# Moving attention operand loads and stack clearing from the constants block into the layer-0 expert block, with a dedicated zero tile, and re-slotting the attention shift stage

A Trainium2 kernel in raw Bass, reviewed for correctness before it was run.

## The reference

~~~python
import numpy as np
import jax
import jax.numpy as jnp
def _softmax(x, axis=-1):
    return jax.nn.softmax(x, axis=axis)
def _gelu(x):
    return jax.nn.gelu(x, approximate=True)
def _silu(x):
    return jax.nn.silu(x)
def _sigmoid(x):
    return jax.nn.sigmoid(x)
def _layernorm(x, axis=-1, eps=1e-05):
    m = jnp.mean(x, axis=axis, keepdims=True)
    v = jnp.var(x, axis=axis, keepdims=True)
    return (x - m) / jnp.sqrt(v + eps)
def _scatter_add(tgt, idx, src, axis=0):
    return tgt.at[idx].add(src)
def _segment_sum(src, seg, n):
    return jax.ops.segment_sum(src, seg, n)
kernel_name = 'mk_recurrent_d2_jaxref_r8_ad037d'
def setup_inputs(seed: int=0):
    np.random.seed(seed)
    _w = jnp.asarray
    def _L0_attn_setup():
        import jax, jax.numpy as jnp
        import numpy as np
        import math
        N_EMBD = 128
        N_HEAD = 16
        HEAD = N_EMBD // N_HEAD
        LAMBDA_INIT = 0.8 - 0.6 * math.exp(-0.3 * (4 - 1))
        EPS = 1e-05
        key = jax.random.key(seed)
        ks = jax.random.split(key, 12)
        s = 1.0 / math.sqrt(N_EMBD)
        inp = {'x': jax.random.normal(ks[0], (2, 256, N_EMBD), dtype=jnp.float32), 'q1_w': jax.random.normal(ks[1], (N_EMBD, N_EMBD), dtype=jnp.float32) * s, 'q2_w': jax.random.normal(ks[2], (N_EMBD, N_EMBD), dtype=jnp.float32) * s, 'k1_w': jax.random.normal(ks[3], (N_EMBD, N_EMBD), dtype=jnp.float32) * s, 'k2_w': jax.random.normal(ks[4], (N_EMBD, N_EMBD), dtype=jnp.float32) * s, 'v_w': jax.random.normal(ks[5], (N_EMBD, 2 * N_EMBD), dtype=jnp.float32) * s, 'c_w': jax.random.normal(ks[6], (2 * N_EMBD, N_EMBD), dtype=jnp.float32) * (1.0 / math.sqrt(2 * N_EMBD)), 'lambda_q1': jax.random.normal(ks[7], (N_HEAD, HEAD), dtype=jnp.float32) * 0.1, 'lambda_k1': jax.random.normal(ks[8], (N_HEAD, HEAD), dtype=jnp.float32) * 0.1, 'lambda_q2': jax.random.normal(ks[9], (N_HEAD, HEAD), dtype=jnp.float32) * 0.1, 'lambda_k2': jax.random.normal(ks[10], (N_HEAD, HEAD), dtype=jnp.float32) * 0.1}
        return inp
    _L0_attn_in = _L0_attn_setup()
    def _L0_ffn_setup():
        import math
        import jax, jax.numpy as jnp
        import numpy as np
        B, S, D, H, E, K = (4, 256, 128, 512, 8, 2)
        CAPACITY_RATIO = 1.05
        key = jax.random.key(seed)
        k0, k1, k2, k3 = jax.random.split(key, 4)
        x = jax.random.normal(k0, (B, S, D), jnp.float32)
        Wg = jax.random.normal(k1, (D, E), jnp.float32) * 0.02
        W1 = jax.random.normal(k2, (E, D, H), jnp.float32) * 0.02
        b1 = jnp.zeros((E, H), jnp.float32)
        W2 = jax.random.normal(k3, (E, H, D), jnp.float32) * 0.02
        b2 = jnp.zeros((E, D), jnp.float32)
        return {'x': x, 'Wg': Wg, 'W1': W1, 'b1': b1, 'W2': W2, 'b2': b2}
    _L0_ffn_in = _L0_ffn_setup()
    def _L1_attn_setup():
        import jax, jax.numpy as jnp
        import numpy as np
        EMBED_DIM = 128
        NUM_HEADS = 16
        HEAD_DIM = EMBED_DIM // NUM_HEADS
        WINDOW = 128
        key = jax.random.key(seed)
        ks = jax.random.split(key, 9)
        B, T, C = (1, 256, EMBED_DIM)
        s = 1.0 / np.sqrt(C)
        inp = {'x': jax.random.normal(ks[0], (B, T, C), dtype=jnp.float32), 'wq': jax.random.normal(ks[1], (C, C), dtype=jnp.float32) * s, 'bq': jnp.zeros((C,), dtype=jnp.float32), 'wk': jax.random.normal(ks[2], (C, C), dtype=jnp.float32) * s, 'bk': jnp.zeros((C,), dtype=jnp.float32), 'wv': jax.random.normal(ks[3], (C, C), dtype=jnp.float32) * s, 'bv': jnp.zeros((C,), dtype=jnp.float32), 'wo': jax.random.normal(ks[4], (C, C), dtype=jnp.float32) * s, 'bo': jnp.zeros((C,), dtype=jnp.float32)}
        return inp
    _L1_attn_in = _L1_attn_setup()
    def _L1_ffn_setup():
        import jax, jax.numpy as jnp
        import numpy as np
        B, S, H = (4, 256, 128)
        D_FF = 4 * H
        NUM_EXPERTS = 8
        TOP_K = 2
        key = jax.random.key(seed)
        ks = jax.random.split(key, 6)
        scale = 0.02
        return {'hidden_states': jax.random.normal(ks[0], (B, S, H), dtype=jnp.float32), 'w_router': jax.random.normal(ks[1], (NUM_EXPERTS, H), dtype=jnp.float32) * scale, 'w1': jax.random.normal(ks[2], (NUM_EXPERTS, D_FF, H), dtype=jnp.float32) * scale, 'b1': jnp.zeros((NUM_EXPERTS, D_FF), dtype=jnp.float32), 'w2': jax.random.normal(ks[3], (NUM_EXPERTS, H, D_FF), dtype=jnp.float32) * scale, 'b2': jnp.zeros((NUM_EXPERTS, H), dtype=jnp.float32)}
    _L1_ffn_in = _L1_ffn_setup()
    _d = {'L0_attn_x': _L0_attn_in['x'], 'L0_attn_q1_w': _L0_attn_in['q1_w'], 'L0_attn_q2_w': _L0_attn_in['q2_w'], 'L0_attn_k1_w': _L0_attn_in['k1_w'], 'L0_attn_k2_w': _L0_attn_in['k2_w'], 'L0_attn_v_w': _L0_attn_in['v_w'], 'L0_attn_c_w': _L0_attn_in['c_w'], 'L0_attn_lambda_q1': _L0_attn_in['lambda_q1'], 'L0_attn_lambda_k1': _L0_attn_in['lambda_k1'], 'L0_attn_lambda_q2': _L0_attn_in['lambda_q2'], 'L0_attn_lambda_k2': _L0_attn_in['lambda_k2'], 'L0_ffn_Wg': _L0_ffn_in['Wg'], 'L0_ffn_W1': _L0_ffn_in['W1'], 'L0_ffn_b1': _L0_ffn_in['b1'], 'L0_ffn_W2': _L0_ffn_in['W2'], 'L0_ffn_b2': _L0_ffn_in['b2'], 'L1_attn_wq': _L1_attn_in['wq'], 'L1_attn_bq': _L1_attn_in['bq'], 'L1_attn_wk': _L1_attn_in['wk'], 'L1_attn_bk': _L1_attn_in['bk'], 'L1_attn_wv': _L1_attn_in['wv'], 'L1_attn_bv': _L1_attn_in['bv'], 'L1_attn_wo': _L1_attn_in['wo'], 'L1_attn_bo': _L1_attn_in['bo'], 'L1_ffn_w_router': _L1_ffn_in['w_router'], 'L1_ffn_w1': _L1_ffn_in['w1'], 'L1_ffn_b1': _L1_ffn_in['b1'], 'L1_ffn_w2': _L1_ffn_in['w2'], 'L1_ffn_b2': _L1_ffn_in['b2']}
    _x0 = _d['L0_attn_x']
    _d['L0_attn_x'] = jax.random.normal(jax.random.fold_in(jax.random.key(seed), 1), (16, 256, 128), dtype=_x0.dtype)
    del _x0
    return _d
def reference(L0_attn_x, L0_attn_q1_w, L0_attn_q2_w, L0_attn_k1_w, L0_attn_k2_w, L0_attn_v_w, L0_attn_c_w, L0_attn_lambda_q1, L0_attn_lambda_k1, L0_attn_lambda_q2, L0_attn_lambda_k2, L0_ffn_Wg, L0_ffn_W1, L0_ffn_b1, L0_ffn_W2, L0_ffn_b2, L1_attn_wq, L1_attn_bq, L1_attn_wk, L1_attn_bk, L1_attn_wv, L1_attn_bv, L1_attn_wo, L1_attn_bo, L1_ffn_w_router, L1_ffn_w1, L1_ffn_b1, L1_ffn_w2, L1_ffn_b2):
    def _L0_attn_ref(x, q1_w, q2_w, k1_w, k2_w, v_w, c_w, lambda_q1, lambda_k1, lambda_q2, lambda_k2):
        import jax, jax.numpy as jnp
        import numpy as np
        import math
        N_EMBD = 128
        N_HEAD = 16
        HEAD = N_EMBD // N_HEAD
        LAMBDA_INIT = 0.8 - 0.6 * math.exp(-0.3 * (4 - 1))
        EPS = 1e-05
        B, T, C = x.shape
        H, hs = (N_HEAD, HEAD)
        def heads(w, d):
            return (x @ w).reshape(B, T, H, d).transpose(0, 2, 1, 3)
        q1 = heads(q1_w, hs)
        q2 = heads(q2_w, hs)
        k1 = heads(k1_w, hs)
        k2 = heads(k2_w, hs)
        v = heads(v_w, 2 * hs)
        scale = 1.0 / math.sqrt(hs)
        causal = jnp.tril(jnp.ones((T, T), dtype=bool))
        neg = jnp.float32(-jnp.inf)
        att1 = jnp.einsum('bhqd,bhkd->bhqk', q1, k1) * scale
        att2 = jnp.einsum('bhqd,bhkd->bhqk', q2, k2) * scale
        att1 = jax.nn.softmax(jnp.where(causal, att1, neg), axis=-1)
        att2 = jax.nn.softmax(jnp.where(causal, att2, neg), axis=-1)
        lam1 = jnp.exp(jnp.sum(lambda_q1 * lambda_k1, axis=-1))
        lam2 = jnp.exp(jnp.sum(lambda_q2 * lambda_k2, axis=-1))
        lam = (lam1 - lam2 + LAMBDA_INIT)[None, :, None, None]
        att = att1 - lam * att2
        y = jnp.einsum('bhqk,bhkd->bhqd', att, v)
        mu = jnp.mean(y, axis=-1, keepdims=True)
        var = jnp.mean(jnp.square(y - mu), axis=-1, keepdims=True)
        y = (y - mu) / jnp.sqrt(var + EPS)
        y = y * (1.0 - LAMBDA_INIT)
        y = y.transpose(0, 2, 1, 3).reshape(B, T, 2 * C)
        return y @ c_w
    def _L0_ffn_ref(x, Wg, W1, b1, W2, b2):
        import math
        import jax, jax.numpy as jnp
        import numpy as np
        B, S, D, H, E, K = (4, 256, 128, 512, 8, 2)
        CAPACITY_RATIO = 1.05
        b, s, d = x.shape
        e = Wg.shape[1]
        n = b * s
        cap = int(math.ceil(n * K / e * CAPACITY_RATIO))
        xf = x.reshape(n, d)
        probs = jax.nn.softmax(xf @ Wg, axis=-1)
        topv, topi = jax.lax.top_k(probs, K)
        gates = topv / jnp.sum(topv, axis=-1, keepdims=True)
        eidx = topi.reshape(-1)
        oh = jax.nn.one_hot(eidx, e, dtype=jnp.int32)
        pos = jnp.sum(jnp.cumsum(oh, axis=0) * oh, axis=-1) - 1
        keep = pos < cap
        dest = jnp.where(keep, eidx * cap + pos, e * cap)
        xr = jnp.repeat(xf, K, axis=0)
        buf = jnp.zeros((e * cap + 1, d), x.dtype).at[dest].set(xr)
        expert_in = buf[:e * cap].reshape(e, cap, d)
        h = jax.nn.gelu(jnp.einsum('ecd,edh->ech', expert_in, W1) + b1[:, None, :])
        y = jnp.einsum('ech,ehd->ecd', h, W2) + b2[:, None, :]
        yf = jnp.concatenate([y.reshape(e * cap, d), jnp.zeros((1, d), y.dtype)], axis=0)
        gathered = yf[dest]
        w = (gates.reshape(-1) * keep.astype(gates.dtype))[:, None]
        out = (gathered * w).reshape(n, K, d).sum(axis=1).reshape(b, s, d)
        return out
    def _L1_attn_ref(x, wq, bq, wk, bk, wv, bv, wo, bo):
        import jax, jax.numpy as jnp
        import numpy as np
        EMBED_DIM = 128
        NUM_HEADS = 16
        HEAD_DIM = EMBED_DIM // NUM_HEADS
        WINDOW = 128
        B, T, C = x.shape
        H, D, W = (NUM_HEADS, HEAD_DIM, WINDOW)
        def proj(w, b):
            return (x @ w.T + b).reshape(B, T, H, D).transpose(0, 2, 1, 3)
        q = proj(wq, bq)
        k = proj(wk, bk)
        v = proj(wv, bv)
        idx = jnp.arange(T)[:, None] + jnp.arange(W)[None, :] - (W - 1)
        valid = idx >= 0
        idxc = jnp.clip(idx, 0, T - 1)
        kw = k[:, :, idxc]
        vw = v[:, :, idxc] * valid[None, None, :, :, None]
        scores = jnp.einsum('bhtd,bhtwd->bhtw', q, kw)
        scores = jnp.where(valid[None, None], scores, 0.0) / np.sqrt(D)
        attn = jax.nn.softmax(scores, axis=-1)
        ctx = jnp.einsum('bhtw,bhtwd->bhtd', attn, vw)
        out = ctx.transpose(0, 2, 1, 3).reshape(B, T, C)
        return out @ wo.T + bo
    def _L1_ffn_ref(hidden_states, w_router, w1, b1, w2, b2):
        import jax, jax.numpy as jnp
        import numpy as np
        B, S, H = (4, 256, 128)
        D_FF = 4 * H
        NUM_EXPERTS = 8
        TOP_K = 2
        Bc, Sc, Hc = hidden_states.shape
        E = w_router.shape[0]
        dtype = hidden_states.dtype
        router_logits = jnp.einsum('bsh,eh->bse', hidden_states, w_router)
        topk_values, topk_indices = jax.lax.top_k(router_logits, TOP_K)
        topk_weights = jax.nn.softmax(topk_values.astype(jnp.float32), axis=-1).astype(dtype)
        combine = jnp.sum(jax.nn.one_hot(topk_indices, E, dtype=dtype) * topk_weights[..., None], axis=-2)
        flat = hidden_states.reshape(-1, Hc)
        cw = combine.reshape(-1, E)
        mixed = jnp.zeros_like(flat)
        for e in range(E):
            h1 = jax.nn.gelu(flat @ w1[e].T + b1[e], approximate=False)
            mixed = mixed + cw[:, e:e + 1] * (h1 @ w2[e].T + b2[e])
        return mixed.reshape(Bc, Sc, Hc)
    x = L0_attn_x
    xn = _layernorm(x, axis=-1)
    s = _L0_attn_ref(xn, L0_attn_q1_w, L0_attn_q2_w, L0_attn_k1_w, L0_attn_k2_w, L0_attn_v_w, L0_attn_c_w, L0_attn_lambda_q1, L0_attn_lambda_k1, L0_attn_lambda_q2, L0_attn_lambda_k2)
    g = _silu(_L0_ffn_ref(xn, L0_ffn_Wg, L0_ffn_W1, L0_ffn_b1, L0_ffn_W2, L0_ffn_b2))
    x = x + s * g
    xn = _layernorm(x, axis=-1)
    s = _L1_attn_ref(xn, L1_attn_wq, L1_attn_bq, L1_attn_wk, L1_attn_bk, L1_attn_wv, L1_attn_bv, L1_attn_wo, L1_attn_bo)
    g = _silu(_L1_ffn_ref(xn, L1_ffn_w_router, L1_ffn_w1, L1_ffn_b1, L1_ffn_w2, L1_ffn_b2))
    x = x + s * g
    return x
_drawn_inputs = setup_inputs
def setup_inputs(seed=0):
    import zlib
    import numpy as np
    out = dict(_drawn_inputs(seed))
    spreads = {'L0_ffn_b1': (0.0, 0.8),
     'L0_ffn_b2': (0.0, 0.518),
     'L1_attn_bq': (0.0, 0.8),
     'L1_attn_bk': (0.0, 2.0),
     'L1_attn_bv': (0.0, 0.8),
     'L1_attn_bo': (0.0, 2.0),
     'L1_ffn_b1': (0.0, 0.8),
     'L1_ffn_b2': (0.0, 0.8)}
    factors = {'L0_attn_q1_w': 3.797,
     'L0_attn_q2_w': 6.199,
     'L0_attn_k1_w': 3.77,
     'L0_attn_k2_w': 6.173,
     'L0_attn_v_w': 3.144,
     'L0_attn_c_w': 3.125,
     'L0_attn_lambda_q1': 8.0,
     'L0_attn_lambda_k1': 8.0,
     'L0_attn_lambda_q2': 8.0,
     'L0_attn_lambda_k2': 8.0,
     'L0_ffn_Wg': 3.59,
     'L0_ffn_W1': 6.743,
     'L0_ffn_W2': 6.125,
     'L1_attn_wq': 8.0,
     'L1_attn_wk': 8.0,
     'L1_attn_wv': 8.0,
     'L1_attn_wo': 7.347,
     'L1_ffn_w_router': 7.532,
     'L1_ffn_w1': 8.0,
     'L1_ffn_w2': 8.0}
    for name, (base, spread) in spreads.items():
        noise = np.random.default_rng([zlib.crc32(name.encode()), seed]).standard_normal(out[name].shape)
        drawn = base * np.exp(spread * noise) if base else spread * noise
        out[name] = jnp.asarray(drawn.astype(out[name].dtype))
    for name, factor in factors.items():
        out[name] = (out[name] * factor).astype(out[name].dtype)
    return out
~~~

## The kernel before

This version passed the check below.

Parts that the change does not touch are left out, as marked.

~~~python
from contextlib import ExitStack
import math
import concourse.bass as bass
from concourse import mybir
ALU = mybir.AluOpType
ACT = mybir.ActivationFunctionType
AX = mybir.AxisListType
F32 = mybir.dt.float32
BF16 = mybir.dt.bfloat16
I32 = mybir.dt.int32
U32 = mybir.dt.uint32
P = 128
BATCH, SEQ, C = 16, 256, 128
NTOK = BATCH * SEQ
NT = NTOK // P
QB = SEQ // P
HEADS = 16
HD = C // HEADS
EXPERTS, HIDDEN, TOPK = 8, 512, 2
HB = HIDDEN // P
CAP = int(math.ceil(NTOK * TOPK / EXPERTS * 1.05))
LAMBDA_INIT = 0.8 - 0.6 * math.exp(-0.3 * (4 - 1))
EPS = 1e-5
SCALE = 1.0 / math.sqrt(HD)
MASKED = -1.0e30
BELOW = -3.0e38
TILES = NTOK * TOPK // P + EXPERTS
Q_PIECE = (0, 0, 0, 1, 1, 2)
K_PIECE = (0, 1, 2, 0, 1, 0)
RUNS = ((0, 3), (3, 2), (5, 1))
SHIFT_ROW = len(Q_PIECE) * HD
NPIECE = 3
class Resident:
    pass
def build_constants(nc, R, D):
    with ExitStack() as ctx:
        sb = lambda name, shape, dt=F32: ctx.enter_context(nc.sbuf_tensor(f"const_{name}", shape, dt))
        lam4, lam_sum, lam_row_t = sb("lam4", [1, 4, C]), sb("lam_sum", [1, 2, HEADS]), sb("lam_row", [1, HEADS])
        ones_bf, zeros_bf = sb("ones_bf", [NPIECE, HEADS * SEQ], BF16), sb("zeros_bf", [NPIECE, HEADS * SEQ], BF16)
        m32 = sb("m32", [P, 4, P])
        loads = ctx.enter_context(nc.semaphore("const_loads"))
        lam_loads = ctx.enter_context(nc.semaphore("lam_loads"))
        filled = ctx.enter_context(nc.semaphore("const_filled"))
        cut = ctx.enter_context(nc.semaphore("const_cut"))
        lam_chain = ctx.enter_context(nc.semaphore("lam_chain"))
        lam_exp = ctx.enter_context(nc.semaphore("lam_exp"))
        lam_row = ctx.enter_context(nc.semaphore("lam_row"))
        lam_spread = ctx.enter_context(nc.semaphore("lam_spread"))
        ones_rows = ctx.enter_context(nc.semaphore("ones_rows"))
        zero_tile_ready = ctx.enter_context(nc.semaphore("zero_tile_ready"))
        block = ctx.enter_context(nc.Block())
        n_loads = [0]
        @block.sync
        def _(sp):
            def load(dst, src):
                n_loads[0] += 1
                sp.dma_start(dst, src).then_inc(loads, 16)
            for t, name in enumerate(("L0_attn_lambda_q1", "L0_attn_lambda_k1", "L0_attn_lambda_q2", "L0_attn_lambda_k2")):
                sp.dma_start(lam4[0:1, t, :], D[name]).then_inc(lam_loads, 16)
            for c in range(4):
                load(R.x[:, c * 8:(c + 1) * 8, :], D["L0_attn_x"].rearrange("(t p) d -> p t d", p=P)[:, c * 8:(c + 1) * 8, :])
            for t, name in enumerate(("L0_attn_q1_w", "L0_attn_k1_w", "L0_attn_q2_w", "L0_attn_k2_w")):
                load(R.wqk[0][:, t, :], D[name])
            load(R.wv[0][:], D["L0_attn_v_w"])
            load(R.wo[0][:], D["L0_attn_c_w"].rearrange("(b p) d -> p b d", p=P))
            load(R.wqk[1][:, 0, :], D["L1_attn_wq"])
            load(R.wqk[1][:, 1, :], D["L1_attn_wk"])
            load(R.wv[1][:], D["L1_attn_wv"])
            load(R.wo[1][:, 0, :], D["L1_attn_wo"])
            load(R.bqk[:, 0:1], D["L1_attn_bq"])
            load(R.bqk[:, 1:2], D["L1_attn_bk"])
            load(R.bv[:], D["L1_attn_bv"])
            load(R.bo[:], D["L1_attn_bo"])
            load(R.wr[0][:], D["L0_ffn_Wg"])
            load(R.wr[1][:], D["L1_ffn_w_router"])
            sp.wait_ge(ones_rows, 1)
            for par in range(2):
                for t in (1, 3):
                    load(R.stack[par][SHIFT_ROW:SHIFT_ROW + NPIECE, t, :, :], ones_bf[:].rearrange("p (h t) -> p h t", h=HEADS))
            load(D["zeros"], zeros_bf[:])
            sp.wait_ge(zero_tile_ready, 1)
            load(D["list_in"].rearrange("(j p) c -> p j c", p=P), R.xn[:, 0:1, :].broadcast_to([P, TILES, C]))
            sp.wait_ge(loads, 16 * n_loads[0])
        @block.gpsimd
        def _(pool):
            nc.gpsimd.memset(R.xn[:, 0, :], 0.0).then_inc(zero_tile_ready, 1)
            nc.gpsimd.memset(R.ident[:], 0.0).then_inc(filled, 1)
            nc.gpsimd.memset(R.ones[:], 1.0).then_inc(filled, 1)
            nc.gpsimd.memset(R.before[:], 1.0).then_inc(filled, 1)
            nc.gpsimd.memset(m32[:], 0.0).then_inc(filled, 1)
            pool.wait_ge(filled, 4)
            nc.gpsimd.affine_select(out=R.ident[:], in_=R.ident[:], compare_op=ALU.not_equal, fill=1.0, base=0,
                                    pattern=[[-1, P]], channel_multiplier=1).then_inc(cut, 1)
            nc.gpsimd.affine_select(out=R.before[:], in_=R.before[:], compare_op=ALU.is_gt, fill=0.0, base=0,
                                    pattern=[[1, P]], channel_multiplier=-1).then_inc(cut, 1)
            nc.gpsimd.affine_select(out=m32[:, 0, :], in_=m32[:, 0, :], compare_op=ALU.is_ge, fill=MASKED, base=0,
                                    pattern=[[-1, P]], channel_multiplier=1).then_inc(cut, 1)
            nc.gpsimd.affine_select(out=m32[:, 1, :], in_=m32[:, 1, :], compare_op=ALU.is_ge, fill=MASKED, base=0,
# ... lines 99 to 101 left out
            nc.gpsimd.affine_select(out=m32[:, 3, :], in_=m32[:, 3, :], compare_op=ALU.is_gt, fill=MASKED, base=0,
                                    pattern=[[-1, P]], channel_multiplier=1).then_inc(cut, 1)
            pool.wait_ge(cut, 6)
            nc.gpsimd.tensor_copy(R.ident_bf[:], R.ident[:])
            D0q, D0k, Wq, Wk = (m32[:, i, :] for i in range(4))
# ... lines 107 to 110 left out
                nc.gpsimd.tensor_copy(R.mask_late_q[:, j, 0:P], Wq)
                nc.gpsimd.tensor_copy(R.mask_late_q[:, j, P:2 * P], D0q)
                nc.gpsimd.tensor_copy(R.mask_early_k[:, j, 0:P], D0k)
                nc.gpsimd.tensor_copy(R.mask_early_k[:, j, P:2 * P], Wk)
            for e in range(EXPERTS):
                nc.gpsimd.memset(R.rank[:, e:e + 1], float(EXPERTS - e))
            nc.gpsimd.iota(R.starts[:], [[P, TILES]], base=0, channel_multiplier=0, allow_small_or_imprecise_dtypes=True)
            nc.gpsimd.iota(R.outside[:], [[0, 1]], base=P - 1, channel_multiplier=-1, allow_small_or_imprecise_dtypes=True).then_inc(cut, 1)
            pool.wait_ge(cut, 7)
            nc.gpsimd.tensor_scalar(R.no_outside[:], R.outside[:], 0.5, BELOW, ALU.is_lt, ALU.mult)
        @block.vector
        def _(dve):
            nc.vector.memset(zeros_bf[:], 0.0)
            nc.vector.memset(ones_bf[:], 1.0)
            for par in range(2):
                for t in range(4):
                    last = nc.vector.memset(R.stack[par][:, t, :, :], 0.0)
            last.then_inc(ones_rows, 1)
            dve.wait_ge(lam_loads, 16 * 4)
            nc.vector.tensor_tensor(lam4[0:1, 0, :], lam4[0:1, 0, :], lam4[0:1, 1, :], ALU.mult).then_inc(lam_chain, 1)
            nc.vector.tensor_tensor(lam4[0:1, 2, :], lam4[0:1, 2, :], lam4[0:1, 3, :], ALU.mult).then_inc(lam_chain, 1)
            dve.wait_ge(lam_chain, 2)
            for i in range(2):
                nc.vector.tensor_reduce(lam_sum[0:1, i, :], lam4[0:1, 2 * i, :].rearrange("p (h d) -> p h d", d=HD),
                                        AX.X, ALU.add).then_inc(lam_chain, 1)
            dve.wait_ge(lam_exp, 1)
            nc.vector.tensor_tensor(lam_row_t[0:1, :], lam_sum[0:1, 0, :], lam_sum[0:1, 1, :], ALU.subtract).then_inc(lam_chain, 1)
            dve.wait_ge(lam_chain, 5)
            nc.vector.tensor_scalar(lam_row_t[0:1, :], lam_row_t[0:1, :], LAMBDA_INIT, None, ALU.add).then_inc(lam_row, 1)
            dve.wait_ge(lam_spread, 1)
# ... lines 141 to 146 left out
        def _(pe):
            pe.wait_ge(lam_row, 1)
            pe.wait_ge(filled, 4)
            nc.tensor.matmul(R.ps[:, 0, 0:HEADS], R.ones[0:1, :], lam_row_t[0:1, :], start=True, stop=True).then_inc(lam_spread, 1)
def build_layernorm(nc, R, layer):
    CH = 4
    TC = NT // CH
    with ExitStack() as ctx:
        sem = lambda name: ctx.enter_context(nc.semaphore(f"ln{layer}_{name}"))
        sb = lambda name, shape: ctx.enter_context(nc.sbuf_tensor(f"ln{layer}_{name}", shape, F32))
        xn = R.xn
        total = sb("total", [P, NT])
        mean = sb("mean", [P, NT])
# ... lines 160 to 169 left out
        def _(dve):
# ... lines 171 to 175 left out
            def mean_of(c):
                link(nc.vector.tensor_reduce(total[:, cs[c]], R.x[:, cs[c], :], AX.X, ALU.add))
                link(nc.vector.tensor_scalar(mean[:, cs[c]], total[:, cs[c]], 1.0 / C, None, ALU.mult))
                nc.vector.tensor_tensor(xn[:, cs[c], :], R.x[:, cs[c], :], wide(mean[:, cs[c]]), ALU.subtract).then_inc(centred, 1)
            def variance(c):
                dve.wait_ge(squared, c + 1)
                link(nc.vector.tensor_reduce(total[:, cs[c]], sq[:], AX.X, ALU.add))
                nc.vector.tensor_scalar(var[:, cs[c]], total[:, cs[c]], 1.0 / C, EPS, ALU.mult, ALU.add).then_inc(var_ready, 1)
            def scale(c):
                dve.wait_ge(rstd_ready, c + 1)
                nc.vector.tensor_tensor(xn[:, cs[c], :], xn[:, cs[c], :], wide(rstd[:, cs[c]]), ALU.mult).then_inc(xn_ready, 1)
            for c in range(CH):
                mean_of(c)
# ... lines 189 to 193 left out
        def _(act):
            for c in range(CH):
                act.wait_ge(centred, c + 1)
                if c:
                    act.wait_ge(var_ready, c)
                nc.scalar.activation(sq[:], xn[:, cs[c], :], ACT.Square).then_inc(squared, 1)
            for i in range(NT // 4):
                act.wait_ge(turned, i + 1)
                nc.scalar.copy(R.xnT[:, i * 4 * P:(i + 1) * 4 * P], R.ps[:, i % 4, :]).then_inc(evacuated, 1)
        @block.gpsimd
        def _(pool):
            nc.gpsimd.memset(half[:], -0.5).then_inc(half_ready, 1)
            pool.wait_ge(half_ready, 1)
            for c in range(CH):
                pool.wait_ge(var_ready, c + 1)
                nc.gpsimd.tensor_tensor(rstd[:, cs[c]], var[:, cs[c]], half[:], ALU.pow).then_inc(rstd_ready, 1)
        @block.tensor
# ... lines 211 to 218 left out
def build_router(nc, R, layer):
    E = EXPERTS
    with ExitStack() as ctx:
        sem = lambda name: ctx.enter_context(nc.semaphore(f"rt{layer}_{name}"))
        sb = lambda name, shape: ctx.enter_context(nc.sbuf_tensor(f"rt{layer}_{name}", shape, F32))
# ... lines 224 to 251 left out
        def _(pe):
# ... lines 253 to 256 left out
            nc.tensor.matmul(R.ps[:, 1, 0:NT * E], R.before[:], flat(chosen[:]), start=True, stop=True)
            nc.tensor.matmul(R.ps[:, 2, 0:NT * E], R.ones[:], flat(chosen[:]), start=True, stop=True).then_inc(counted, 1)
        @block.scalar
        def _(act):
# ... lines 261 to 263 left out
        def _(dve):
# ... lines 265 to 302 left out
            for k in range(TOPK):
                link(nc.vector.tensor_tensor(picked[:], onehot[k][:], place[:], ALU.mult))
                link(nc.vector.tensor_reduce(top_rank[:], picked[:], AX.X, ALU.add))
                link(nc.vector.tensor_copy(R.slot[:, :, k], top_rank[:]))
            link(nc.vector.tensor_tensor(past[:], R.starts[0:1, :].unsqueeze(2).broadcast_to([1, TILES, E]),
                                         ends[0:1, :].unsqueeze(1).broadcast_to([1, TILES, E]), ALU.is_ge))
            link(nc.vector.tensor_reduce(owner[:], past[:], AX.X, ALU.add))
            link(nc.vector.tensor_scalar(owner[:], owner[:], float(EXPERTS - 1), None, ALU.min))
# ... lines 311 to 320 left out
def build_experts(nc, R, D, layer):
    gelu = ACT.Gelu if layer else ACT.Gelu_apprx_tanh
    W1, W2, B1, B2 = 0, HIDDEN, HIDDEN + HB * C, HIDDEN + HB * C + HB
    WIDTH = B2 + C
    DEPTH = 4
    with ExitStack() as ctx:
        sem = lambda name: ctx.enter_context(nc.semaphore(f"ex{layer}_{name}"))
        sb = lambda name, shape, dt=F32: ctx.enter_context(nc.sbuf_tensor(f"ex{layer}_{name}", shape, dt))
        weights = sb("weights", [P, EXPERTS, WIDTH])
        w = [sb(f"w{q}", [P, WIDTH]) for q in range(DEPTH)]
        rows = [sb(f"rows{q}", [P, C]) for q in range(DEPTH)]
        slots = [[sb(f"slots{q}{k}", [P, 1], U32) for k in range(TOPK)] for q in range(DEPTH)]
        rowsT = [sb(f"rowsT{p}", [P, P]) for p in range(2)]
        hid = [sb(f"hid{p}", [P, HB, P]) for p in range(2)]
        result = [sb(f"result{q}", [P, C]) for q in range(DEPTH)]
        passed = R.passed
        weights_in = sem("weights_in")
        staged = sem("staged")
        scattered = [sem(f"scattered{q}") for q in range(DEPTH)]
        loaded = [sem(f"loaded{q}") for q in range(DEPTH)]
        stored = [sem(f"stored{q}") for q in range(DEPTH)]
        turned, turned_out, up, act_done, down, result_ready = (
            sem(n) for n in ("turned", "turned_out", "up", "act_done", "down", "result_ready"))
        block = ctx.enter_context(nc.Block())
        hid_ps, out_ps, turn_ps = ([R.ps[:, 2 * i + p, :] for p in range(2)] for i in range(3))
        def wait(eng, s, value):
            if not (isinstance(value, int) and value <= 0):
                eng.wait_ge(s, value)
        def lone_wait(eng, s, value):
            if not (isinstance(value, int) and value <= 0):
                eng.wait_ge(s, value)
                eng.sem_inc(passed, 1)
        def dispatch(eng, body):
            body(0)
            with eng.Fori(0, NT // DEPTH - 1) as i:
                body(i + 1)
        def schedule(eng, body):
            for r in range(-3, 1):
                body(0, r)
            for r in range(-3, 1):
                body(1, r)
            with eng.Fori(0, TILES // DEPTH - 3) as i:
                for r in range(-3, 1):
                    body(i + 2, r)
            for j in range(TILES // DEPTH - 1, TILES // DEPTH + 1):
                for r in range(-3, 1):
                    body(j, r)
        def at(j, r, ahead):
            turn, q = j + (r + ahead) // DEPTH, (r + ahead) % DEPTH
            if isinstance(turn, int) and not 0 <= turn < TILES // DEPTH:
                return None
            return turn, q, turn * DEPTH + q
        @block.gpsimd
        def _(pool):
            def body(j):
                for q in range(DEPTH):
                    lone_wait(pool, staged, j * DEPTH + (q + 1))
                    for k in range(TOPK):
                        nc.gpsimd.indirect_dma_start(D["list_in"], bass.IndirectOffsetOnAxis(slots[q][k][:], 0),
                                                     rows[q][:], None).then_inc(scattered[q], 16)
            dispatch(pool, body)
        @block.sync
        def _(sp):
            for e0 in range(0, EXPERTS, 4):
                es = slice(e0, e0 + 4)
                sp.dma_start(weights[:, es, W1:W2], D[f"L{layer}_w1"][es].rearrange("e p h -> p e h")).then_inc(weights_in, 16)
                for hb in range(HB):
                    sp.dma_start(weights[:, es, W2 + hb * C:W2 + (hb + 1) * C],
                                 D[f"L{layer}_w2"][es, hb * P:(hb + 1) * P, :].rearrange("e p d -> p e d")).then_inc(weights_in, 16)
            sp.dma_start(weights[:, :, B1:B2], D[f"L{layer}_b1"].rearrange("e p h -> p e h")).then_inc(weights_in, 16)
            b2 = D[f"L{layer}_ffn_b2"]
            sp.dma_start(weights[:, :, B2:WIDTH], bass.AP(b2.tensor, b2.offset, [[0, P], [C, EXPERTS], [1, C]])).then_inc(weights_in, 16)
            for q in range(DEPTH):
                sp.wait_ge(scattered[q], NT // DEPTH * 16 * TOPK)
            for t in range(2):
                sp.dma_start(rows[t][:], D["list_in"][t * P:(t + 1) * P, :]).then_inc(loaded[t], 16)
            def body(j, r):
                tile = at(j, r, 5)
                if tile:
                    turn, q, t = tile
                    lone_wait(sp, turned, t - (DEPTH - 1))
                    sp.dma_start(rows[q][:], D["list_in"][bass.ds(t * P, P), :]).then_inc(loaded[q], 16)
                tile = at(j, r, -1)
                if tile:
                    turn, q, t = tile
# ... lines 406 to 408 left out
            for q in range(DEPTH):
                sp.wait_ge(stored[q], TILES // DEPTH * 16)
        @block.tensor
        def _(pe):
            def body(j, r):
                tile = at(j, r, 2)
                if tile:
                    turn, q, t = tile
                    lone_wait(pe, loaded[q], turn * 16 + 16)
                    wait(pe, turned_out, t - 1)
                    nc.tensor.transpose(turn_ps[q % 2][:, 0:P], rows[q][:], R.ident[:]).then_inc(turned, 1)
                tile = at(j, r, 1)
                if tile:
# ... lines 422 to 428 left out
                tile = at(j, r, 0)
                if tile:
                    turn, q, t = tile
                    lone_wait(pe, act_done, t + 1)
                    lone_wait(pe, result_ready, t - 1)
                    for hb in range(HB):
                        last = nc.tensor.matmul(out_ps[q % 2][:, 0:C], hid[q % 2][:, hb, :], w[q][:, W2 + hb * C:W2 + (hb + 1) * C],
                                                start=(hb == 0), stop=(hb == HB - 1))
                    last.then_inc(down, 1)
            schedule(pe, body)
        @block.scalar
        def _(act):
            def body(j, r):
                tile = at(j, r, 1)
                if tile:
                    turn, q, t = tile
                    lone_wait(act, down, t - 1)
                    act.wait_ge(up, t + 1)
                    for hb in range(HB):
                        last = nc.scalar.activation(hid[q % 2][:, hb, :], hid_ps[q % 2][:, hb * P:(hb + 1) * P], gelu,
                                                    bias=w[q][:, B1 + hb:B1 + hb + 1])
                    last.then_inc(act_done, 1)
            schedule(act, body)
        @block.vector
        def _(dve):
            def stage(j):
                for q in range(DEPTH):
                    lone_wait(dve, scattered[q], j * (16 * TOPK))
                    nc.vector.tensor_copy(rows[q][:], R.xn[:, bass.ds(j * DEPTH + q, 1), :].rearrange("p o c -> p (o c)"))
                    for k in range(TOPK):
                        last = nc.vector.tensor_copy(slots[q][k][:], R.slot[:, bass.ds(j * DEPTH + q, 1), k])
# ... lines 460 to 478 left out
def build_attention(nc, R, D, layer):
    A = 2 if layer == 0 else 1
    T = 2 * A
    VD = HD * (2 if layer == 0 else 1)
    VW = 32
    STRIPS = P // VW
    DV = HEADS * VD
    DB = DV // P
    UNITS = 6 * A
    BANKS = 2 * UNITS
    GROUPS = 2 * A
    LOADS = (len(RUNS) * 2 + 1) * 16
    LAST = BATCH - 1
    if layer == 0:
        ORDER = (("qk0", 0), ("qk1", 1), ("turn10", 2), ("turn11", 2), ("v", 5),
                 ("turn00", 8), ("turn01", 8), ("shift", 10), ("rows", 11), ("out", 11))
        DIVIDE = {3: 1, 9: 0}
        SIGMOID = 10
        LEAD_SLOTS = 10
        SPLIT = {2: (0,), 3: (1,), 4: (2,)}
    else:
        ORDER = (("qk0", 0), ("qk1", 1), ("turn00", 2), ("turn01", 2), ("v", 3), ("shift", 4), ("rows", 4), ("out", 5))
        DIVIDE = {3: 0}
        SIGMOID = 5
        LEAD_SLOTS = 5
        SPLIT = {1: (0, 1), 2: (2,)}
    SLOT = dict(ORDER)
    NAMES = [n for n, _ in ORDER]
    USES = len(NAMES)
    LEAD = {n: tuple(range(-(-n * UNITS // LEAD_SLOTS), -(-(n + 1) * UNITS // LEAD_SLOTS))) for n in range(LEAD_SLOTS)}
    LAST_LEAD = max(LEAD)
    def has(step, name):
        if not isinstance(step, int):
            return True
        if name.startswith("qk"):
            return step + 2 <= LAST
        if name in ("v", "shift", "maxima"):
            return 0 <= step + 1 <= LAST
        if name in ("rows", "out", "last", f"turn{A - 1}0", f"turn{A - 1}1"):
            return 0 <= step - 1 <= LAST
        return 0 <= step <= LAST
    FIRST_FULL = 2
# ... lines 521 to 525 left out
    with ExitStack() as ctx:
        sem = lambda name: ctx.enter_context(nc.semaphore(f"at{layer}_{name}"))
        def sb(name, shape, dt=F32):
            return ctx.enter_context(nc.sbuf_tensor(f"at{layer}_{name}", shape, dt))
        xb = [sb(f"xb{p}", [P, SEQ]) for p in range(2)]
        whole = sb("whole", [P, T, SEQ])
        pieces = sb("pieces", [P, T, NPIECE, SEQ], BF16)
        v = [sb(f"v{p}", [P, QB, HEADS, VW]) for p in range(2)]
        maxima = sb("maxima", [P, QB, A * HEADS])
# ... lines 535 to 591 left out
        G = [R.ps[:, i, :] for i in range(2)]
        s_bank, t_bank = ([R.ps[:, 2 * u + i, :] for i in range(2)] for u in (1, 2))
        Y = [R.ps[:, 6 + i, :].rearrange("p (f s) -> p f s", f=2) for i in range(2)]
# ... lines 595 to 615 left out
        def _(pool):
            def head_norm(b):
                LINKS = 5 + 2 * 4
                n = [0]
                def link(ins):
                    n[0] += 1
                    ins.then_inc(norm_chain, 1)
                    lone_wait(pool, norm_chain, b * LINKS + n[0])
                y0, y1, sqv = (t[:].rearrange("p q h d -> p (q h) d") for t in (*y, sq))
                wide = lambda a: a.unsqueeze(2).broadcast_to([P, QB * HEADS, VD])
                def add_up(values):
                    w = VD // 2
                    while w:
                        dst = sqv[:, :, 0:w] if w > 1 else stat[:].unsqueeze(2)
                        link(nc.gpsimd.tensor_tensor(dst, values[:, :, 0:w], values[:, :, w:2 * w], ALU.add))
                        values, w = sqv, w // 2
                lone_wait(pool, divided, b * A + A)
                link(nc.gpsimd.tensor_tensor(y0, y0, y1, ALU.subtract))
                add_up(y0)
# ... lines 635 to 641 left out
                nc.gpsimd.tensor_tensor(rstd[:], stat[:], half[:], ALU.pow).then_inc(rstd_ready, 1)
                lone_wait(pool, rstd_ready, b + 1)
                nc.gpsimd.tensor_tensor(out_rows[:].rearrange("p q (h d) -> p (q h) d", d=VD), y0, wide(rstd[:]), ALU.mult).then_inc(rows_ready, 1)
            def fetch_ffn(b):
                nc.gpsimd.tensor_copy(slot[:].rearrange("p (t k) -> p t k", k=TOPK), R.slot[:, bass.ds(b * QB, QB), :]).then_inc(slot_ready, 1)
                lone_wait(pool, slot_ready, b + 1)
                for t in range(QB):
                    for k in range(TOPK):
# ... lines 650 to 652 left out
            def mix_ffn(b):
                lone_wait(pool, gathered, (b + 1) * (16 * QB * TOPK))
                for t in range(QB):
                    for k in range(TOPK):
                        coef = R.gate[:, bass.ds(b * QB + t, 1), k].broadcast_to([P, C])
                        nc.gpsimd.tensor_tensor(chosen_y[t][k][:], chosen_y[t][k][:], coef, ALU.mult).then_inc(mix_chain, 1)
                lone_wait(pool, mix_chain, b * 6 + 4)
                for t in range(QB):
                    nc.gpsimd.tensor_tensor(ffn[:, t, :], chosen_y[t][0][:], chosen_y[t][1][:], ALU.add).then_inc(mix_chain, 1)
                lone_wait(pool, mix_chain, b * 6 + 6)
                pool.sem_inc(ffn_ready, 1)
            def gate(step, b):
                tiles = bass.ds(b * QB, QB)
                lone_wait(pool, g_free, use(step, "out") + 1)
                nc.gpsimd.tensor_tensor(s_rows[:], s_rows[:], ffn[:], ALU.mult).then_inc(times_g, 1)
                lone_wait(pool, silu_ready, b + 1)
                lone_wait(pool, times_g, b * 2 + 1)
                nc.gpsimd.tensor_tensor(s_rows[:], s_rows[:], silu[:], ALU.mult).then_inc(times_g, 1)
                lone_wait(pool, times_g, b * 2 + 2)
                nc.gpsimd.tensor_tensor(R.x[:, tiles, :], R.x[:, tiles, :], s_rows[:], ALU.add).then_inc(gated, 1)
            if layer == 0:
                nc.gpsimd.memset(half[:], -0.5).then_inc(half_ready, 1)
                pool.wait_ge(half_ready, 1)
            for vt in v:
                nc.gpsimd.memset(vt[:], 0.0).then_inc(v_clear, 1)
            pool.wait_ge(v_clear, 2)
            for vt in v:
                nc.gpsimd.memset(vt[:, :, :, VD:VD + 1], 1.0).then_inc(v_ones, 1)
# ... lines 681 to 691 left out
        def _(sp):
# ... lines 693 to 697 left out
            def fill_stack(step, b, r, a):
                lone_wait(sp, pieces_out, b * 16 + 16)
                lone_wait(sp, t_full, step * BANKS if layer else step * BANKS + 12 * (a + 1))
                for tensor, which in enumerate((Q_PIECE, K_PIECE)):
                    for first, n in RUNS:
                        piece = scr[2 * a + tensor, which[first]]
                        src = bass.AP(piece.tensor, piece.offset, [[C * SEQ if tensor else 0, n], [HEADS * SEQ, HD], [1, HEADS * SEQ]])
                        sp.dma_start(stack_of(r, a, tensor)[first * HD:(first + n) * HD].rearrange("r h s -> r (h s)"), src).then_inc(stacked[a], 16)
                sp.dma_start(stack_of(r, a, 0)[SHIFT_ROW:SHIFT_ROW + NPIECE],
                             D["zeros"].rearrange("p (h t) -> p h t", h=HEADS)).then_inc(stacked[a], 16)
            def fill_shift(b, r):
                lone_wait(sp, shift_in, b * (16 * A))
# ... lines 710 to 733 left out
        def _(pe):
# ... lines 735 to 828 left out
            def project_out(step):
                bank = general(step, "out")
                lone_wait(pe, g_free, use(step, "rows") + 1)
                for qb in range(QB):
                    for db in range(DB):
# ... lines 834 to 874 left out
        def _(act):
            act.wait_ge(v_ones, 2)
            def copy_tokens(step, b, p):
                if not isinstance(step, int) or step >= 0:
                    lone_wait(act, g_full, use(step - 1, "v") + 1)
                nc.scalar.copy(xb[p][:], R.xnT[:, bass.ds(b * SEQ, SEQ)]).then_inc(xb_ready, 1)
            def copy_qk(step, b, i):
                if i == 0:
# ... lines 883 to 885 left out
                if layer:
                    nc.scalar.activation(whole[:, i, :], bank[:, 0:SEQ], ACT.Identity, bias=R.bqk[:, i:i + 1])
                    nc.scalar.activation(pieces[:, i, 0, :], bank[:, 0:SEQ], ACT.Identity, bias=R.bqk[:, i:i + 1]).then_inc(g_free, 1)
                else:
                    src = bank.rearrange("p (t s) -> p t s", t=A)
                    nc.scalar.copy(whole[:, A * i:A * i + A, :], src)
                    nc.scalar.copy(pieces[:, A * i:A * i + A, 0, :], src).then_inc(g_free, 1)
            def copy_v(step, p):
                lone_wait(act, weighed, step * (2 * GROUPS))
                act.wait_ge(g_full, use(step, "v") + 1)
                nc.scalar.copy(v[p][:, :, :, 0:VD], bank_of(step, "v")[:, 0:QB * DV].rearrange("p (k h d) -> p k h d", k=QB, d=VD)).then_inc(g_free, 1)
            def exp(b, n):
                if n % 3 == 0:
# ... lines 899 to 902 left out
            def copy_weighed(b, g):
                act.wait_ge(weighed, b * (2 * GROUPS) + 2 * (g + 1))
                nc.scalar.copy(weighed_t[:, g // 2, g % 2, :, :], Y[g % 2]).then_inc(y_free, 1)
            def exp_ffn(b):
                act.wait_ge(ffn_ready, b + 1)
                nc.scalar.activation(silu[:], ffn[:], ACT.Exp, scale=-1.0).then_inc(silu_exp, 1)
            def copy_rows(step):
                act.wait_ge(g_full, use(step, "rows") + 1)
                nc.scalar.copy(yT[:].rearrange("p b s -> p (b s)"), bank_of(step, "rows")[:, 0:DB * SEQ]).then_inc(g_free, 1)
            def copy_turned(step, b, a, qb):
                if qb == 0:
                    lone_wait(act, divided, (b - 1) * A + a + 1)
                act.wait_ge(g_full, use(step, f"turn{a}{qb}") + 1)
                nc.scalar.copy(weighed_q[:, a, qb, :, :], bank_of(step, f"turn{a}{qb}").rearrange("p (h d) -> p h d", d=VW)[:, :, 0:VD + 1]).then_inc(g_free, 1)
            def copy_shift(step, b, p):
                lone_wait(act, shift_out, b * 16)
                act.wait_ge(g_full, use(step, "shift") + 1)
                src = bank_of(step, "shift")[0:A * HEADS, 0:SEQ]
                nc.scalar.copy(shift_t[:], src)
                nc.scalar.copy(shift_p[:, 0, :], src).then_inc(g_free, 1)
                if layer:
                    lone_wait(act, divided, b - 1)
                    nc.scalar.activation(zero_exp[p][:], shift[p][:, 0, :], ACT.Exp, scale=SCALE).then_inc(zero_ready, 1)
            def copy_out(step, b):
                act.wait_ge(g_full, use(step, "out") + 1)
                nc.scalar.copy(s_rows[:], bank_of(step, "out")[:, 0:QB * C].rearrange("p (t c) -> p t c", t=QB)).then_inc(g_free, 1)
            def general_use(step, r, name):
                if name.startswith("qk"):
# ... lines 931 to 959 left out
        def _(dve):
            def split(step, b, part):
                if part == 0:
                    dve.wait_ge(g_free, use(step, "qk1") + 1)
                    nc.vector.tensor_tensor(whole[:], whole[:], pieces[:, :, 0, :], ALU.subtract).then_inc(split_chain, 1)
                elif part == 1:
# ... lines 966 to 979 left out
            def negate(b, p):
                dve.wait_ge(s_free, b * BANKS + BANKS)
                if layer:
                    nc.vector.tensor_scalar(maxima[:, 0, :], maxima[:, 0, :], R.no_outside[:, 0:1], None, ALU.max).then_inc(max_ready, 1)
                    dve.wait_ge(max_ready, b + 1)
                nc.vector.tensor_scalar(shift[p][:], maxima[:], -1.0, None, ALU.mult).then_inc(shift_ready, 1)
            def split_shift(step, b):
                dve.wait_ge(g_free, use(step, "shift") + 1)
                nc.vector.tensor_tensor(shift_r[:], shift_t[:], shift_p[:, 0, :], ALU.subtract).then_inc(shift_chain, 1)
                dve.wait_ge(shift_chain, b * 2 + 1)
# ... lines 990 to 997 left out
            def divide(step, b, p, a):
                LINKS = 3
# ... lines 1000 to 1023 left out
            def body(step, r):
                par = r % 2
                for n in range(UNITS):
                    if has(step, "maxima"):
                        for m in LEAD.get(n, ()):
                            search(step + 1, m)
                        if n == LAST_LEAD:
                            negate(step + 1, 1 - par)
                    if has(step, "shift") and n == SLOT["shift"]:
                        split_shift(step, step + 1)
                    if n in DIVIDE:
                        a = DIVIDE[n]
                        if has(step, f"turn{a}1"):
                            late = a == A - 1
                            divide(step, step - 1 if late else step, 1 - par if late else par, a)
                    if has(step, "qk1"):
                        for part in SPLIT.get(n, ()):
                            split(step, step + 2, part)
# ... lines 1042 to 1044 left out
def build(nc, D):
    D["list_in"] = nc.dram_tensor("list_in", (TILES * P, C), F32).ap()
    D["list_out"] = nc.dram_tensor("list_out", (TILES * P, C), F32).ap()
    D["scratch_pieces"] = nc.dram_tensor("scratch_pieces", (4, NPIECE, C, SEQ), BF16).ap()
    D["scratch_shift"] = nc.dram_tensor("scratch_shift", (2 * HEADS, NPIECE, SEQ), BF16).ap()
    D["zeros"] = nc.dram_tensor("zeros", (NPIECE, HEADS * SEQ), BF16).ap()
    with ExitStack() as ctx:
        def sb(name, shape, dt=F32):
            return ctx.enter_context(nc.sbuf_tensor(name, shape, dt))
        R = Resident()
        R.ps = ctx.enter_context(nc.psum_tensor("ps", [P, 8, 512], F32))
        R.passed = ctx.enter_context(nc.semaphore("passed"))
        R.x = sb("x", [P, NT, C])
        R.xnT = sb("xnT", [P, NTOK])
        R.xn = sb("xn", [P, NT, C])
        R.gate = sb("gate", [P, NT, TOPK])
        R.slot = sb("slot", [P, NT, TOPK], U32)
        R.owner = sb("owner", [1, TILES], I32)
        R.starts = sb("starts", [P, TILES])
        R.wqk = [sb("wqk0", [P, 4, C]), sb("wqk1", [P, 2, C])]
        R.wv = [sb("wv0", [P, 2 * C]), sb("wv1", [P, C])]
        R.wo = [sb("wo0", [P, 2, C]), sb("wo1", [P, 1, C])]
        R.bqk = sb("bqk", [P, 2])
        R.bv = sb("bv", [1, C])
        R.bo = sb("bo", [1, C])
        R.wr = [sb(f"wr{l}", [P, EXPERTS]) for l in range(2)]
        R.rank = sb("rank", [P, EXPERTS])
        R.ident = sb("ident", [P, P])
        R.ident_bf = sb("ident_bf", [P, P], BF16)
        R.ones = sb("ones", [P, P])
        R.before = sb("before", [P, P])
        R.mask_diag_q = sb("mask_diag_q", [P, 4, P], BF16)
# ... lines 1077 to 1081 left out
        R.no_outside = sb("no_outside", [P, 1])
        R.stack = [sb(f"stack{p}", [P, 4, HEADS, SEQ], BF16) for p in range(2)]
        build_constants(nc, R, D)
        for layer in range(2):
# ... lines 1086 to 1089 left out
def kernel(**inputs):
# ... lines 1091 to 1111 left out
    for name, a in laid.items():
        a = _np.ascontiguousarray(a)
        arrays[f"in_{name}"] = a
        D[name] = nc.dram_tensor(f"in_{name}", a.shape, _mybir.dt.from_np(a.dtype), kind="ExternalInput").ap()
    out = nc.dram_tensor("out_dram", (BATCH, SEQ, C), F32, kind="ExternalOutput").ap()
# ... lines 1117 to 1121 left out
~~~

## The change

The change shortens the start-up block so that layernorm and routing can begin sooner. Attention weights, the ones rows, the cleared stacks and the DRAM zero rows are now prepared during layer-0 expert dispatch, with ScalarE doing the fills. The clearing of `list_in` runs in the background from its own zero tile and is awaited only before the first scatter. In attention, layer 0 finishes its maximum search and shift one unit earlier, while layer 1 issues `rows` ahead of `shift`.

~~~diff
--- before.py
+++ after.py
@@ -35,9 +35,8 @@
 def build_constants(nc, R, D):
     with ExitStack() as ctx:
         sb = lambda name, shape, dt=F32: ctx.enter_context(nc.sbuf_tensor(f"const_{name}", shape, dt))
         lam4, lam_sum, lam_row_t = sb("lam4", [1, 4, C]), sb("lam_sum", [1, 2, HEADS]), sb("lam_row", [1, HEADS])
-        ones_bf, zeros_bf = sb("ones_bf", [NPIECE, HEADS * SEQ], BF16), sb("zeros_bf", [NPIECE, HEADS * SEQ], BF16)
         m32 = sb("m32", [P, 4, P])
         loads = ctx.enter_context(nc.semaphore("const_loads"))
         lam_loads = ctx.enter_context(nc.semaphore("lam_loads"))
         filled = ctx.enter_context(nc.semaphore("const_filled"))
@@ -45,9 +44,8 @@
         lam_chain = ctx.enter_context(nc.semaphore("lam_chain"))
         lam_exp = ctx.enter_context(nc.semaphore("lam_exp"))
         lam_row = ctx.enter_context(nc.semaphore("lam_row"))
         lam_spread = ctx.enter_context(nc.semaphore("lam_spread"))
-        ones_rows = ctx.enter_context(nc.semaphore("ones_rows"))
         zero_tile_ready = ctx.enter_context(nc.semaphore("zero_tile_ready"))
         block = ctx.enter_context(nc.Block())
         n_loads = [0]
         @block.sync
@@ -58,33 +56,16 @@
             for t, name in enumerate(("L0_attn_lambda_q1", "L0_attn_lambda_k1", "L0_attn_lambda_q2", "L0_attn_lambda_k2")):
                 sp.dma_start(lam4[0:1, t, :], D[name]).then_inc(lam_loads, 16)
             for c in range(4):
                 load(R.x[:, c * 8:(c + 1) * 8, :], D["L0_attn_x"].rearrange("(t p) d -> p t d", p=P)[:, c * 8:(c + 1) * 8, :])
-            for t, name in enumerate(("L0_attn_q1_w", "L0_attn_k1_w", "L0_attn_q2_w", "L0_attn_k2_w")):
-                load(R.wqk[0][:, t, :], D[name])
-            load(R.wv[0][:], D["L0_attn_v_w"])
-            load(R.wo[0][:], D["L0_attn_c_w"].rearrange("(b p) d -> p b d", p=P))
-            load(R.wqk[1][:, 0, :], D["L1_attn_wq"])
-            load(R.wqk[1][:, 1, :], D["L1_attn_wk"])
-            load(R.wv[1][:], D["L1_attn_wv"])
-            load(R.wo[1][:, 0, :], D["L1_attn_wo"])
-            load(R.bqk[:, 0:1], D["L1_attn_bq"])
-            load(R.bqk[:, 1:2], D["L1_attn_bk"])
-            load(R.bv[:], D["L1_attn_bv"])
-            load(R.bo[:], D["L1_attn_bo"])
             load(R.wr[0][:], D["L0_ffn_Wg"])
             load(R.wr[1][:], D["L1_ffn_w_router"])
-            sp.wait_ge(ones_rows, 1)
-            for par in range(2):
-                for t in (1, 3):
-                    load(R.stack[par][SHIFT_ROW:SHIFT_ROW + NPIECE, t, :, :], ones_bf[:].rearrange("p (h t) -> p h t", h=HEADS))
-            load(D["zeros"], zeros_bf[:])
             sp.wait_ge(zero_tile_ready, 1)
-            load(D["list_in"].rearrange("(j p) c -> p j c", p=P), R.xn[:, 0:1, :].broadcast_to([P, TILES, C]))
+            sp.dma_start(D["list_in"].rearrange("(j p) c -> p j c", p=P), R.zero_tile[:].unsqueeze(1).broadcast_to([P, TILES, C])).then_inc(R.list_clear, 16)
             sp.wait_ge(loads, 16 * n_loads[0])
         @block.gpsimd
         def _(pool):
-            nc.gpsimd.memset(R.xn[:, 0, :], 0.0).then_inc(zero_tile_ready, 1)
+            nc.gpsimd.memset(R.zero_tile[:], 0.0).then_inc(zero_tile_ready, 1)
             nc.gpsimd.memset(R.ident[:], 0.0).then_inc(filled, 1)
             nc.gpsimd.memset(R.ones[:], 1.0).then_inc(filled, 1)
             nc.gpsimd.memset(R.before[:], 1.0).then_inc(filled, 1)
             nc.gpsimd.memset(m32[:], 0.0).then_inc(filled, 1)
@@ -119,14 +100,8 @@
             pool.wait_ge(cut, 7)
             nc.gpsimd.tensor_scalar(R.no_outside[:], R.outside[:], 0.5, BELOW, ALU.is_lt, ALU.mult)
         @block.vector
         def _(dve):
-            nc.vector.memset(zeros_bf[:], 0.0)
-            nc.vector.memset(ones_bf[:], 1.0)
-            for par in range(2):
-                for t in range(4):
-                    last = nc.vector.memset(R.stack[par][:, t, :, :], 0.0)
-            last.then_inc(ones_rows, 1)
             dve.wait_ge(lam_loads, 16 * 4)
             nc.vector.tensor_tensor(lam4[0:1, 0, :], lam4[0:1, 0, :], lam4[0:1, 1, :], ALU.mult).then_inc(lam_chain, 1)
             nc.vector.tensor_tensor(lam4[0:1, 2, :], lam4[0:1, 2, :], lam4[0:1, 3, :], ALU.mult).then_inc(lam_chain, 1)
             dve.wait_ge(lam_chain, 2)
@@ -333,8 +308,11 @@
         rowsT = [sb(f"rowsT{p}", [P, P]) for p in range(2)]
         hid = [sb(f"hid{p}", [P, HB, P]) for p in range(2)]
         result = [sb(f"result{q}", [P, C]) for q in range(DEPTH)]
         passed = R.passed
+        if layer == 0:
+            ones_bf, zeros_bf = sb("ones_bf", [NPIECE, HEADS * SEQ], BF16), sb("zeros_bf", [NPIECE, HEADS * SEQ], BF16)
+            attn_loads, stacks_clear = sem("attn_loads"), sem("stacks_clear")
         weights_in = sem("weights_in")
         staged = sem("staged")
         scattered = [sem(f"scattered{q}") for q in range(DEPTH)]
         loaded = [sem(f"loaded{q}") for q in range(DEPTH)]
@@ -349,8 +327,31 @@
         def lone_wait(eng, s, value):
             if not (isinstance(value, int) and value <= 0):
                 eng.wait_ge(s, value)
                 eng.sem_inc(passed, 1)
+        def load_for_attention(sp):
+            n_loads = [0]
+            def load(dst, src):
+                n_loads[0] += 1
+                sp.dma_start(dst, src).then_inc(attn_loads, 16)
+            for t, name in enumerate(("L0_attn_q1_w", "L0_attn_k1_w", "L0_attn_q2_w", "L0_attn_k2_w")):
+                load(R.wqk[0][:, t, :], D[name])
+            load(R.wv[0][:], D["L0_attn_v_w"])
+            load(R.wo[0][:], D["L0_attn_c_w"].rearrange("(b p) d -> p b d", p=P))
+            load(R.wqk[1][:, 0, :], D["L1_attn_wq"])
+            load(R.wqk[1][:, 1, :], D["L1_attn_wk"])
+            load(R.wv[1][:], D["L1_attn_wv"])
+            load(R.wo[1][:, 0, :], D["L1_attn_wo"])
+            load(R.bqk[:, 0:1], D["L1_attn_bq"])
+            load(R.bqk[:, 1:2], D["L1_attn_bk"])
+            load(R.bv[:], D["L1_attn_bv"])
+            load(R.bo[:], D["L1_attn_bo"])
+            sp.wait_ge(stacks_clear, 1)
+            for par in range(2):
+                for t in (1, 3):
+                    load(R.stack[par][SHIFT_ROW:SHIFT_ROW + NPIECE, t, :, :], ones_bf[:].rearrange("p (h t) -> p h t", h=HEADS))
+            load(D["zeros"], zeros_bf[:])
+            sp.wait_ge(attn_loads, 16 * n_loads[0])
         def dispatch(eng, body):
             body(0)
             with eng.Fori(0, NT // DEPTH - 1) as i:
                 body(i + 1)
@@ -371,8 +372,9 @@
                 return None
             return turn, q, turn * DEPTH + q
         @block.gpsimd
         def _(pool):
+            pool.wait_ge(R.list_clear, 16)
             def body(j):
                 for q in range(DEPTH):
                     lone_wait(pool, staged, j * DEPTH + (q + 1))
                     for k in range(TOPK):
@@ -389,8 +391,10 @@
                                  D[f"L{layer}_w2"][es, hb * P:(hb + 1) * P, :].rearrange("e p d -> p e d")).then_inc(weights_in, 16)
             sp.dma_start(weights[:, :, B1:B2], D[f"L{layer}_b1"].rearrange("e p h -> p e h")).then_inc(weights_in, 16)
             b2 = D[f"L{layer}_ffn_b2"]
             sp.dma_start(weights[:, :, B2:WIDTH], bass.AP(b2.tensor, b2.offset, [[0, P], [C, EXPERTS], [1, C]])).then_inc(weights_in, 16)
+            if layer == 0:
+                load_for_attention(sp)
             for q in range(DEPTH):
                 sp.wait_ge(scattered[q], NT // DEPTH * 16 * TOPK)
             for t in range(2):
                 sp.dma_start(rows[t][:], D["list_in"][t * P:(t + 1) * P, :]).then_inc(loaded[t], 16)
@@ -437,8 +441,17 @@
                     last.then_inc(down, 1)
             schedule(pe, body)
         @block.scalar
         def _(act):
+            if layer == 0:
+                spread = lambda a, shape: a.unsqueeze(1).broadcast_to(shape)
+                nc.scalar.copy(ones_bf[:].rearrange("p (n c) -> p n c", c=C), spread(R.ones[0:NPIECE, :], [NPIECE, HEADS * SEQ // C, C]))
+                nc.scalar.copy(zeros_bf[:].rearrange("p (n c) -> p n c", c=C), spread(R.zero_tile[0:NPIECE, :], [NPIECE, HEADS * SEQ // C, C]))
+                for par in range(2):
+                    for t in range(4):
+                        last = nc.scalar.copy(R.stack[par][:, t, :, :].rearrange("p h (n c) -> p (h n) c", c=C),
+                                              spread(R.zero_tile[:], [P, HEADS * SEQ // C, C]))
+                last.then_inc(stacks_clear, 1)
             def body(j, r):
                 tile = at(j, r, 1)
                 if tile:
                     turn, q, t = tile
@@ -490,15 +503,15 @@
     LOADS = (len(RUNS) * 2 + 1) * 16
     LAST = BATCH - 1
     if layer == 0:
         ORDER = (("qk0", 0), ("qk1", 1), ("turn10", 2), ("turn11", 2), ("v", 5),
-                 ("turn00", 8), ("turn01", 8), ("shift", 10), ("rows", 11), ("out", 11))
+                 ("turn00", 8), ("turn01", 8), ("shift", 9), ("rows", 11), ("out", 11))
         DIVIDE = {3: 1, 9: 0}
         SIGMOID = 10
-        LEAD_SLOTS = 10
+        LEAD_SLOTS = 9
         SPLIT = {2: (0,), 3: (1,), 4: (2,)}
     else:
-        ORDER = (("qk0", 0), ("qk1", 1), ("turn00", 2), ("turn01", 2), ("v", 3), ("shift", 4), ("rows", 4), ("out", 5))
+        ORDER = (("qk0", 0), ("qk1", 1), ("turn00", 2), ("turn01", 2), ("v", 3), ("rows", 4), ("shift", 5), ("out", 5))
         DIVIDE = {3: 0}
         SIGMOID = 5
         LEAD_SLOTS = 5
         SPLIT = {1: (0, 1), 2: (2,)}
@@ -1053,14 +1066,16 @@
             return ctx.enter_context(nc.sbuf_tensor(name, shape, dt))
         R = Resident()
         R.ps = ctx.enter_context(nc.psum_tensor("ps", [P, 8, 512], F32))
         R.passed = ctx.enter_context(nc.semaphore("passed"))
+        R.list_clear = ctx.enter_context(nc.semaphore("list_clear"))
         R.x = sb("x", [P, NT, C])
         R.xnT = sb("xnT", [P, NTOK])
         R.xn = sb("xn", [P, NT, C])
         R.gate = sb("gate", [P, NT, TOPK])
         R.slot = sb("slot", [P, NT, TOPK], U32)
         R.owner = sb("owner", [1, TILES], I32)
+        R.zero_tile = sb("zero_tile", [P, C])
         R.starts = sb("starts", [P, TILES])
         R.wqk = [sb("wqk0", [P, 4, C]), sb("wqk1", [P, 2, C])]
         R.wv = [sb("wv0", [P, 2 * C]), sb("wv1", [P, C])]
         R.wo = [sb("wo0", [P, 2, C]), sb("wo1", [P, 1, C])]
~~~

## The check

The check is the build for the chip, then a run in the instruction-level simulator with its race detector on. The run must end, and the outputs must be finite and agree with the reference within bounds. The ways it can end:

A. it passes
B. a data race: two accesses to the same memory (SBUF, PSUM or DRAM) that nothing orders, a PSUM bank conflict among them
C. a semaphore race: a wait that different increments can meet, or an increment or clear that is not ordered with a wait and can change what the wait sees
D. deadlock or hang: instructions wait on each other for ever, whether the build finds the cycle, the simulator stops, or the run times out
E. NaN or inf turns up in an output or on the way
F. wrong values: finite, but they differ from the reference by more than the check allows
G. a read of memory that was never written or still holds another tile's data, or an access out of bounds
H. the build refuses the kernel: no space, an operand or instruction that the hardware rules do not allow, or a check of the builder such as low-precision accumulation
I. the chip stops the program with an error

## The review, before the run

**Clearing of `list_in`.** The DMA now reads `R.zero_tile`, is issued after `sp.wait_ge(zero_tile_ready, 1)`, and increments `R.list_clear` by 16. It may outlive the constants block. Its source is resident and never rewritten, and its semaphore is resident too, so nothing it uses can be recycled. Layernorm and router do not touch `list_in`. Pool executes `pool.wait_ge(R.list_clear, 16)` before any scatter. SP reads the list only after all four `scattered[q]` reach 8·16·2 = 256, which orders those reads behind the clear as well. In layer 1 the wait is already met.

**Counts.** The constants block now has 4 + 2 = 6 counted loads, and SP waits for 96. `load_for_attention` issues 4 + 10 weight and bias loads, 4 ones-row loads and 1 store of zeros. That is 19 DMAs, and SP waits for 304 before moving on. `ones_bf` and `zeros_bf` therefore cannot be freed while being read. `weights_in` is untouched.

**ScalarE fills.** There are two 4096-element copies and eight stack copies, and only the last increments `stacks_clear`. The file already relies on in-order completion here: `copy_qk` writes `whole`, then signals on the `pieces` copy. The shapes agree: 16·256/128 = 32, so source and destination are both [P, 32, 128] or [3, 32, 128]. The split-and-merge rearrange has the same form as `"p q (h d) -> p (q h) d"` in use elsewhere. Zero and one are exact in bf16. These copies wait for nothing, so SP cannot hang on `stacks_clear`.

**First readers of the moved operands.** `wqk`, `wv`, `wo`, the biases, the stacks and `D["zeros"]` are attention operands. SP's final wait and the block boundary precede attention. `wr` and `x` stay in the constants block, where layernorm and router need them.

**SBUF space.** Expert tiles were 36,992 + 18,496 + 2,048 + 32 + 1,024 + 4,096 + 2,048 = 64,736 bytes per partition. The two bf16 tiles add 16,384 even though they have three rows, giving 81,120. Residents come to about 129.5 kB, of which the stacks are 65,536; four 1 KiB masks are assumed because some declarations are not shown. The sum is about 210.6 kB. The Trainium skill's SBUF page gives about 208 KiB usable, or 212,992 bytes. It fits with roughly 2 kB left.

**Layer 0 slots.** `LEAD_SLOTS = 9` over 12 units gives (0,1), 2, 3, (4,5), 6, 7, (8,9), 10, 11, so every unit is covered once. The last search and `negate` fall at n = 8, and `shift` at 9. DVE at n = 9 runs `split_shift` and then `divide` for a = 0. Both wait on ScalarE copies that do not depend on that divide. Lead 6 moves from n = 5 to n = 4, so its stack wait must be keyed by lead number; that code is not shown.

**Layer 1 order.** `rows` becomes use 5 and `shift` use 6 of eight, so they swap banks. `project_out` waits for `use(step, "rows") + 1`, which still means that `yT` has been copied. At step −1 the uses are qk0, qk1, v, shift. Parity taken from the name's position would put v and shift on one bank. `bank_of(step, ...)` takes the step, which points to parity from the running count and gives 0,1,0,1. The full-step base of 2 + 4 + 4 + 8 = 18 is even.

**Deadlock in layer 1.** `shift` now sits in the last unit, so next-batch scores must not be issued before it. The `"last"` entry in `has` shows the final weighing lagging into the next step, which suggests that scores do not run ahead. `rows` needs the divide at unit 3 and nothing from `shift`. `copy_shift` waits for `divided` ≥ b − 1 = step, which that divide reaches. `shift[p]` is rewritten two steps later, behind `split_shift`.

**Numerics.** No arithmetic changes.

The place that deserves the least trust is the layer-1 re-ordering, because its bank and wait helpers are partly hidden. The SBUF margin comes next.

A 77%, B 6%, C 2%, D 5%, E 1%, F 2%, G 1%, H 5%, I 1%.

Forecast: A

## The result

The version passed the check.

## Why

The check passed, so each ordering below held in that run. No run with a part left out is shown, so the broken variants are not run.

**Background clear of `list_in`.** The DMA can outlive the constants block, because `sp.wait_ge(loads, 16 * n_loads[0])` counts only 4 + 2 = 6 loads and no longer includes it. Two things make that safe.
- Its source is `R.zero_tile`, written once and signalled through `zero_tile_ready`. The old source, `R.xn[:, 0:1, :]`, is overwritten by the layernorm's `mean_of`. With that source the same uncounted DMA would have had nothing printed to order it before the subtraction into `xn`.
- Its semaphore is created in `build`, so it stays allocated after the constants block is left.

The later writers of `list_in` are held by `pool.wait_ge(R.list_clear, 16)`, ahead of every scatter. Without that line a late zero could overwrite a scattered row. SP reads the list only after each `scattered[q]` reaches 8 · 16 · 2 = 256, so its reads also follow the clear.

**Operands loaded in the expert block.** `load_for_attention` issues 4 + 10 weight and bias loads, 4 ones-row loads and one store of zeros. SP waits for 19 · 16 = 304 before going on. That wait keeps `ones_bf` and `zeros_bf` alive while they are read, and it completes the operands before attention starts.

The ones rows go into stacks that ScalarE first clears. `sp.wait_ge(stacks_clear, 1)` stands between the two. Without it, a late zero copy could erase rows 48 to 50 of tensors 1 and 3. ScalarE's fills come first in its program and wait for nothing, so this wait cannot close a cycle.

**Shapes.** HEADS · SEQ / C is 32, so the broadcast sources and the split views have equal shapes. Zeros and ones are exact in bf16.

**Layer 0 slots.** With `LEAD_SLOTS = 9` every one of the 12 units is searched once, and the last search and `negate` fall at n = 8. `split_shift` stands at n = 9, later in VectorE's program. Had `shift` moved before the last lead, `split_shift` would have stood ahead of the `negate` that produces its input, and VectorE could have waited on itself.

**Layer 1 order.** `rows` and `shift` exchange uses 5 and 6. The printed consumers ask for `use(step, name)` and `bank_of(step, name)`, which points to numbers taken from `ORDER` instead of fixed ones. A hard-coded use number for either stage could have met the wrong copy or bank.

**Space.** Two three-row tiles reserve 16,384 bytes on every partition in the layer-0 expert block, and `zero_tile` adds 512 bytes for the whole kernel. The build accepted the sum.

The evidence does not settle how much SBUF is left, since some declarations are left out. It does not show the bodies of `use` and `bank_of`, nor the TensorE order around the swapped stages. It also gives no times, so any gain from the overlap is unmeasured.

## On a chip

The pass does not show how the longer overlap behaves on silicon, and no chip run is shown. The single increment after ten ScalarE copies needs the earlier copies to have landed when the last completes; the Trainium skill's PSUM page calls the ScalarE queue strict FIFO but does not state that separately. Whether the moved loads save time is likewise not run.

## The review in hindsight

The review's forecast was right. The deciding step was the treatment of the detached clear: "Its source is resident and never rewritten, and its semaphore is resident too", joined to the scatter's own wait. The count of 19 loads against 304 then closed the lifetime of the two temporary tiles.

Three places were looser than they read. The bank question was settled by what "points to parity from the running count", which is an inference from a call signature; the pass agrees with it but the helper is not printed.

The review names lead 6 as moving to another unit. Leads 5, 9, 10 and 11 move one unit earlier as well.

The line that `shift[p]` is rewritten "behind `split_shift`" is too short. In layer 1, `copy_shift` raises `g_free` before its `zero_exp` activation reads `shift[p]`, so the same batch's `split_shift` does not cover that read. The next batch's does, because its `g_free` increment comes from a later ScalarE instruction.

## What to carry to other kernels

When a DMA is allowed to outlive the block that issues it, check at least three things: its source must stay allocated and unwritten until it has been read, its semaphore must stay allocated, and each later access to its destination must be ordered behind the DMA's completion. When loads move to another block, count them again against the wait and add their staging tiles to that block's SBUF peak; a tile with few rows still costs its bytes on all partitions. When pipeline stages are re-slotted, lay out each engine's program order again and confirm that the producer still stands before every wait for it.
